# A change to a kernel

A Trainium2 kernel in raw Bass. Each change is traced through the code before it is run; then its result is given, and at the end why.

## The inputs

The reference program's inputs, by name, type and shape:

~~~text
x: float32 [50000, 256]
src: int32 [12500]
dst: int32 [12500]
L0_gnn_W: float32 [256, 8, 32]
L0_gnn_att_src: float32 [8, 32]
L0_gnn_att_dst: float32 [8, 32]
L0_gnn_bias: float32 [256]
L1_gnn_thetas: float32 [3, 256, 256]
L1_gnn_phis: float32 [3, 256, 256]
L1_gnn_gammas: float32 [3, 256]
L1_gnn_betas: float32 [3, 256]
~~~

## The kernel

This version passes the check below. Parts that the changes do not touch are left out, as marked.

~~~python
from contextlib import ExitStack
import struct
import concourse.bass as bass
from concourse import mybir
from concourse.alu_op_type import AluOpType as ALU
ACT = mybir.ActivationFunctionType
AX = mybir.AxisListType
F32 = mybir.dt.float32
I32 = mybir.dt.int32
P = 128
N = 50000
E = 12500
D = 256
H = 8
HD = D // H
L = 3
G = 4
SUP = G * P
NS = -(-E // SUP)
EP = NS * SUP
NC = EP // P
EPS = 1e-5
SLOPE = 0.2
BIG = 1e30
SKIP = 65536
ZERO_SLOT = EP - 1
assert E < EP and EP < P * P and N < SKIP
MID = 25000
UP = 24872
DOWN = 57895
PAD_ID = 57384
PAD_KEY = struct.unpack("<f", struct.pack("<I", ((PAD_ID - UP) << 16) | PAD_ID))[0]
IDP = 125
IDC = E // IDP
assert IDP * IDC == E and MID - UP >= 128 and DOWN - N < SKIP // 2 + DOWN
NB = P // H
BQ = EP // NB
assert NB * BQ == EP
# ... lines 39 to 45 stand in the diff
assert ROOT * ROOT == D
def gnn(nc, x, src, dst, w, att_src, att_dst, bias, theta_t, phi_t, gammas, betas, out):
    ctx = ExitStack()
    with ctx:
        def sem(name):
            return ctx.enter_context(nc.semaphore(name))
        def sb(name, shape, dt=F32):
            return ctx.enter_context(nc.sbuf_tensor(name, shape, dt))
        same_dram = nc.dram_tensor("same", (EP,), F32).ap()
        next_dram = nc.dram_tensor("next_same", (EP,), F32).ap()
        neg_dram = nc.dram_tensor("not_same", (EP,), F32).ap()
        end_dram = nc.dram_tensor("last_of", (EP,), F32).ap()
        slot_dram = nc.dram_tensor("slot_of", (P * (-(-N // P)), 1), I32).ap()
        score_dram = nc.dram_tensor("scores", (H, EP), F32).ap()
        alpha_dram = nc.dram_tensor("alphas", (H, EP), F32).ap()
        xd_dram = nc.dram_tensor("x_dst", (EP, D), F32).ap()
        x1_dram = nc.dram_tensor("x1", (N, D), F32).ap()
# ... lines 63 to 69 stand in the diff
            return arena[0:rows, lo:lo + n]
        ident = sb("ident", [P, P])
        shift_down = sb("shift_down", [P, P])
# ... lines 73 to 79 stand in the diff
        w_sb = sb("w_sb", [P, 2, D])
        v_att = sb("v_att", [P, 2, 2, H])
        gb = sb("gb", [P, 2, L, 2])
        eps_b = sb("eps_b", [P, 1])
        idx = sb("idx", [P, 6, NC], I32)
        slot_of_pos = sb("slot_of_pos", [P, NC], I32)
        slot = sb("slot", [P, NC], I32)
        D_DST, S_SRC, D_SRC, S_DST, D_END, S_END = range(6)
        ps = ctx.enter_context(nc.psum_tensor("ps", [P, 8, 512], F32))
        bank = [ps[:, i, :] for i in range(8)]
        s_const = sem("const")
        s_key_pad = sem("key_pad")
        s_ids = sem("ids")
        s_params = sem("params")
        s_bias = sem("bias")
        s_signs = sem("signs")
        s_sign_col = sem("sign_col")
        s_keys = sem("keys")
        s_sort = sem("sort")
        s_sort_turned = sem("sort_turned")
        s_decoded = sem("decoded")
        s_edge_cols = sem("edge_cols")
        s_masks = sem("masks")
        s_masks_stored = sem("masks_stored")
        s_lists = sem("lists")
        s_lists_turned = sem("lists_turned")
        s_idx = sem("idx")
        s_weights = sem("weights")
        s_theta = sem("theta")
        s_phi = sem("phi")
        s_slot_init = sem("slot_init")
# ... lines 111 to 113 left out
        s_pre_x = [sem(f"pre_x_{b}") for b in range(PRE_RING)]
# ... lines 115 to 121 left out
        s_pre_stored = [sem(f"pre_stored_{b}") for b in range(PRE_RING)]
        s_row_got = [sem("row_got_0"), sem("row_got_1")]
        s_row_turned = sem("row_turned")
        s_row_kept = sem("row_kept")
        s_xd_stored = [sem("xd_stored_0"), sem("xd_stored_1")]
        s_logits = sem("logits")
        s_score = sem("score")
        s_score_stored = [sem("score_stored_0"), sem("score_stored_1")]
        s_h_done = sem("h_done")
# ... lines 131 to 134 left out
        s_soft = sem("soft")
        s_soft_flags = sem("soft_flags")
# ... lines 137 to 143 left out
        s_num = sem("num")
        s_num_turned = sem("num_turned")
# ... lines 146 to 158 left out
        s_conv_kept = sem("conv_kept")
        s_near_kept = sem("near_kept")
        s_far_got = [sem(f"far_got_{b}") for b in range(3)]
        s_far_done = sem("far_done")
        s_near_done = sem("near_done")
        s_conv_scan = sem("conv_scan")
        s_conv_summed = sem("conv_summed")
        s_conv_ends = sem("conv_ends")
        s_conv_squared = sem("conv_squared")
        s_agg_turned = sem("agg_turned")
        s_agg_kept = sem("agg_kept")
        s_agg_stored = [sem("agg_stored_0"), sem("agg_stored_1")]
        s_agg_ready = sem("agg_ready")
        s_bn_steps = sem("bn_steps")
        s_bn_std = sem("bn_std")
        s_bn_var = sem("bn_var")
        s_bn_ready = sem("bn_ready")
        s_c_steps = sem("c_steps")
        s_c_turned = sem("c_turned")
        s_state = sem("state")
        s_state_c = sem("state_c")
        s_fin_rows = sem("fin_rows")
        s_fin_x = [sem("fin_x_0"), sem("fin_x_1")]
        s_fin_sum = sem("fin_sum")
        s_fin_put = [sem("fin_put_0"), sem("fin_put_1")]
        s_fin_done = sem("fin_done")
        s_dense_x = [sem(f"dense_x_{b}") for b in range(DENSE_RING)]
        s_dense_y = sem("dense_y")
        s_dense_squares = sem("dense_squares")
        s_dense_std = sem("dense_std")
        s_dense_newton = sem("dense_newton")
# ... lines 190 to 229 stand in the diff
        carry_col = sb("carry_col", [P, 2])
        MR = 3
# ... lines 232 to 238 stand in the diff
        inv1 = sb("inv1", [P, 2, G])
        step1 = sb("step1", [P, G])
        shift1 = sb("shift1", [P, 2, G])
        RC = 3
        conv_in = part_of(0, 6144).rearrange("p (b a g f) -> p b a g f", b=RC, a=2, g=G)
        far_t = part_of(6144, 2048).rearrange("p (b j q) -> p b j q", b=2, j=2)
        near_t = part_of(8192, 2048).rearrange("p (b j q) -> p b j q", b=2, j=2)
        agg_rows = part_of(10240, 2048).rearrange("p (b g f) -> p b g f", b=2, g=G)
# ... lines 247 to 255 stand in the diff
        bn_scale = sb("bn_scale", [P, 2])
        bn_shift = sb("bn_shift", [P, 2])
        y_tile = part_of(0, DENSE_RING * PR * D).rearrange("p (b r f) -> p b r f", b=DENSE_RING, r=PR)
        fin_x = part_of(10240, 2048).rearrange("p (b g f) -> p b g f", b=2, g=G)
        fin_rows = part_of(12288, 2048).rearrange("p (b g f) -> p b g f", b=2, g=G)
        fin_t = part_of(14336, 2048).rearrange("p (b j q) -> p b j q", b=2, j=2)
        unused = part_of(16384, PR * D).rearrange("p (r f) -> p r f", r=PR)
        c_rows = part_of(18944, D)
        cvec = sb("cvec", [P, 2])
        cmean = sb("cmean", [P, 2])
        cmat = part_of(19200, P)
        msq = sb("msq", [P, DENSE_RING, PR])
        def in_steps(stages, count):
            for s in range(count + max(lag for lag, _ in stages)):
                for lag, f in stages:
                    if 0 <= s - lag < count:
                        f(s - lag)
        def node_rows(g):
            if g == PG:
                return slice(PG * P * PR, N), PTAIL, 1
            return slice(g * P * PR, (g + 1) * P * PR), P, PR
        def setup_pool(pl):
            pl.memset(sort_buf[0], PAD_KEY).then_inc(s_key_pad, 1)
            pl.memset(ident[:, :], 0.0).then_inc(s_const, 1)
            pl.memset(signs[:, :, :], 1.0).then_inc(s_const, 1)
            pl.wait_ge(s_const, 2)
            pl.affine_select(out=ident[:, :], in_=ident[:, :], compare_op=ALU.not_equal, fill=1.0, base=0,
                             pattern=[[-1, P]], channel_multiplier=1).then_inc(s_const, 1)
            def flip(k, period, lo, hi):
                pl.memset(signs[:, k, :].rearrange("p (a b) -> p a b", b=period)[:, :, lo:hi], -1.0).then_inc(s_signs, 1)
            flip(0, 2, 1, 2)
# ... lines 287 to 293 left out
            pl.memset(slot_fill, ZERO_SLOT).then_inc(s_const, 1)
# ... lines 295 to 307 left out
        def setup_sync(sp):
            for k, ids in enumerate((dst, src)):
                sp.dma_start(ids_i[0:IDP, k, :], ids[0:E].rearrange("(p q) -> p q", q=IDC)).then_inc(s_ids, 16)
            sp.dma_start(rbias[:, :], bias.partition_broadcast(P)).then_inc(s_bias, 16)
            sp.dma_start(w_sb[:, :, :], w.rearrange("(k p) n -> p k n", p=P)).then_inc(s_params, 16)
            sp.dma_start(att[:, 0, :], att_src.partition_broadcast(P)).then_inc(s_params, 16)
            sp.dma_start(att[:, 1, :], att_dst.partition_broadcast(P)).then_inc(s_params, 16)
# ... lines 315 to 319 left out
            sp.dma_start(slot_dram.rearrange("(p r) c -> p (r c)", p=P), slot_fill).then_inc(s_slot_init, 16)
        PARAMS = 6 * 16
        def keys_dve(v):
# ... lines 323 to 330 left out
            i, f, m, top, ti = (a[0:IDP, :, :] for a in (ids_i, ids_f, id_sel, id_top, id_top_i))
# ... lines 332 to 338 left out
            keys = sort_buf[0].bitcast(I32).rearrange("p (k q) -> p k q", k=2)
            for k in range(2):
                s(v.tensor_tensor(keys[0:IDP, k, 0:IDC], ti[:, k, :], i[:, 1 - k, :], ALU.bitwise_or))
        turned_keys = [bank[5][:, 0:2 * P], bank[6][:, 0:2 * P]]
        def sort_dve(v):
# ... lines 344 to 349 left out
            def flip_free(k):
                nonlocal n
                a = sort_buf[cur].rearrange("p (l q) -> p l q", l=2)
                v.tensor_tensor(a, a, signs[:, k, :].unsqueeze(1).to_broadcast([P, 2, P]), ALU.mult).then_inc(s_sort, 1)
                n += 1
                done()
            def flip_partition(k):
                nonlocal n
                v.tensor_scalar(sort_buf[cur], sort_buf[cur], sign_col[:, k:k + 1], None, ALU.mult).then_inc(s_sort, 1)
                n += 1
                done()
            def exchange(source, bit):
                nonlocal n, cur
                a = source.rearrange("p (x t b) -> p x t b", t=2, b=1 << bit)
                o = sort_buf[1 - cur].rearrange("p (x t b) -> p x t b", t=2, b=1 << bit)
# ... lines 365 to 369 left out
            def exchange_turned(source, bit):
                nonlocal n, cur
                a = source.rearrange("p (x t b) -> p x t b", t=2, b=1 << bit)
                c = sort_buf[cur].rearrange("p (x t b) -> p x t b", t=2, b=1 << bit)
                o = sort_buf[1 - cur].rearrange("p (x t b) -> p x t b", t=2, b=1 << bit)
# ... lines 375 to 383 left out
            for k in range(1, 7):
                for bit in range(k - 1, -1, -1):
                    exchange(sort_buf[cur], bit)
# ... lines 387 to 392 left out
            for bit in range(6, -1, -1):
                exchange(sort_buf[cur], bit)
            for k in range(8, 15):
# ... lines 396 to 399 left out
                for bit in range(k - 9, -1, -1):
                    exchange(sort_buf[cur], bit)
# ... lines 402 to 404 left out
                for bit in range(5, -1, -1):
                    exchange(sort_buf[cur], bit)
# ... lines 407 to 424 left out
        def sort_pe(pe):
            pe.wait_ge(s_const, 3)
            pe.wait_ge(s_signs, SIGNS)
            for c, k in enumerate((0, 2, 3, 4, 5, 6, 7, 8)):
                pe.transpose(bank[7][:, c:c + 1], signs[0:1, k, :], ident[0:1, 0:1]).then_inc(s_sign_col, 1)
            for i, (n, cur) in enumerate(SORT_MARKS):
                pe.wait_ge(s_sort, n)
                for k in range(2):
                    pe.transpose(turned_keys[i % 2][:, k * P:(k + 1) * P], sort_buf[cur][:, k * P:(k + 1) * P], ident[:, :]).then_inc(s_sort_turned, 1)
        def lists_dve(v):
            keys = sort_buf[SORTED].bitcast(I32)
# ... lines 436 to 441 left out
            s(v.tensor_scalar(low_i, keys, 0xFFFF, None, ALU.bitwise_and))
            s(v.tensor_scalar(top_i, keys, 16, 0xFFFF, ALU.logical_shift_right, ALU.bitwise_and))
            s(v.tensor_copy(low_f.rearrange("p k q -> p (k q)"), low_i))
            s(v.tensor_copy(top_f, top_i))
            s(v.tensor_scalar(top_sel, top_f, float(SKIP // 2), None, ALU.is_ge))
            s(v.tensor_scalar(top_add, top_f, -2.0, float(DOWN - UP), ALU.mult, ALU.add))
            s(v.tensor_tensor(top_add, top_add, top_sel, ALU.mult))
            s(v.scalar_tensor_tensor(ext[:, :, 1:P + 1], top_f.rearrange("p (k q) -> p k q", k=2), float(UP + 1),
                                     top_add.rearrange("p (k q) -> p k q", k=2), ALU.add, ALU.add))
            v.wait_ge(s_edge_cols, 2)
            s(v.tensor_copy(ext[:, :, 0], bank[7][:, 8:10]))
            s(v.tensor_copy(ext[:, :, P + 1], bank[7][:, 10:12]))
            s(v.tensor_tensor(cont, ext[:, :, 1:P + 2], ext[:, :, 0:P + 1], ALU.is_equal))
            v.scalar_tensor_tensor(end_id, cont[:, :, 1:P + 1], float(SKIP), ext[:, :, 1:P + 1], ALU.mult, ALU.add).then_inc(s_lists, 1)
            v.tensor_scalar(s_mask[:, 0, :], cont[:, 1, 0:P], BIG, -BIG, ALU.mult, ALU.add).then_inc(s_masks, 1)
            v.tensor_scalar(s_mask[:, 1, :], cont[:, 1, 1:P + 1], -1.0, 1.0, ALU.mult, ALU.add).then_inc(s_masks, 1)
            v.wait_ge(s_lists_turned, 6)
            quad = bank[0].rearrange("p (i q) -> p i q", q=P)
            v.tensor_scalar(idx[:, D_DST:S_SRC + 1, :], quad[:, 0:2, 0:NC], -1.0, float(N - 1), ALU.add, ALU.min).then_inc(s_idx, 1)
            v.tensor_scalar(idx[:, D_SRC:S_DST + 1, :], quad[:, 2:4, 0:NC], float(N - 1), None, ALU.min).then_inc(s_idx, 1)
            v.tensor_scalar(idx[:, D_END:S_END + 1, :], bank[1].rearrange("p (i q) -> p i q", q=P)[:, 0:2, 0:NC], -1.0, None, ALU.add).then_inc(s_idx, 1)
        def lists_pe(pe):
            pe.wait_ge(s_const, CONST)
            pe.wait_ge(s_decoded, 8)
            pe.matmul(bank[7][:, 8:10], shift_down[:, :], ext[:, :, P], start=True, stop=True).then_inc(s_edge_cols, 1)
            pe.matmul(bank[7][:, 10:12], shift_up[:, :], ext[:, :, 1], start=True, stop=True).then_inc(s_edge_cols, 1)
            for k in range(2):
                pe.transpose(bank[0][:, k * P:(k + 1) * P], ext[:, k, 1:P + 1], ident[:, :]).then_inc(s_lists_turned, 1)
            for k in range(2):
                pe.transpose(bank[0][:, (2 + k) * P:(3 + k) * P], low_f[:, k, :], ident[:, :]).then_inc(s_lists_turned, 1)
            pe.wait_ge(s_lists, 1)
            for k in range(2):
                pe.transpose(bank[1][:, k * P:(k + 1) * P], end_id[:, k, :], ident[:, :]).then_inc(s_lists_turned, 1)
        def lists_sync(sp):
# ... lines 476 to 478 left out
            put(same_dram, cont[0:NC, 0, 0:P])
            put(next_dram, cont[0:NC, 0, 1:P + 1])
            sp.wait_ge(s_masks, 2)
            put(neg_dram, s_mask[0:NC, 0, :])
            put(end_dram, s_mask[0:NC, 1, :])
            sp.wait_ge(s_masks_stored, 64)
        def soft_masks_sync(sp):
# ... lines 486 to 488 left out
            for flat, tile in ((same_dram, sm), (next_dram, nx)):
                for h in range(H):
                    sp.dma_start(tile[h * NB:(h + 1) * NB, :], flat.rearrange("(b q) -> b q", q=BQ)).then_inc(s_soft_in, 16)
        def weights_dve(v):
# ... lines 493 to 499 left out
            for a in range(2):
                for k in range(2):
                    s(v.tensor_tensor(watt, w_sb[:, k, :], att[:, a, :], ALU.mult))
                    s(v.tensor_reduce(v_att[:, a, k, :], watt.rearrange("p (h d) -> p h d", h=H), AX.X, ALU.add))
        def slots_pool(pl):
            pl.wait_ge(s_idx, 3)
            pl.wait_ge(s_slot_init, 16)
            for c in range(NC):
                pl.indirect_dma_start(slot_dram[:, :], bass.IndirectOffsetOnAxis(ap=idx[:, S_END, c:c + 1], axis=0),
                                      slot_of_pos[:, c:c + 1], None, bounds_check=N - 1, oob_is_err=False).then_inc(s_slot_put, 16)
# ... lines 510 to 513 left out
        def pre_load(a, g):
            rows, p, r = node_rows(g)
            b, u = g % PRE_RING, g // PRE_RING
            if u:
                a.wait_ge(s_pre_stored[b], 16 * u)
            a.dma_start(pre[0:p, b, 0:r, :], x[rows, :].rearrange("(p r) f -> p r f", r=r)).then_inc(s_pre_x[b], 16)
        def pre_store(a, g):
            rows, p, r = node_rows(g)
            b = g % PRE_RING
            a.wait_ge(s_pre_normed, g + 1)
            a.dma_start(x1_dram[rows, :].rearrange("(p r) f -> p r f", r=r), pre[0:p, b, 0:r, :]).then_inc(s_pre_stored[b], 16)
# ... lines 525 to 528 left out
        def pre_stats(v, g):
            rows, p, r = node_rows(g)
            b, u, e = g % PRE_RING, g // PRE_RING, g % 2
# ... lines 532 to 550 left out
        def pre_finish(v, g):
            rows, p, r = node_rows(g)
            b, e = g % PRE_RING, g % 2
            i, d, var = inv[0:p, b, 0:r], step[0:p, 0:r], mv[0:p, e, 0:r, 1]
            v.wait_ge(s_pre_std, g + 1)
            if g >= PRE_RING:
                v.wait_ge(s_pre_normed, g - PRE_RING + 1)
# ... lines 558 to 565 left out
            v.scalar_tensor_tensor(shift[0:p, b, 0:r], mv[0:p, e, 0:r, 0], -1.0, i, ALU.mult, ALU.mult).then_inc(s_pre_shift, 1)
            v.wait_ge(s_pre_shift, g + 1)
        def pre_norm(a, g):
            rows, p, r = node_rows(g)
            b = g % PRE_RING
            a.wait_ge(s_pre_shift, g + 1)
            for n in range(r):
                o = pre[0:p, b, n, :]
                m = a.activation(o, o, ACT.Identity, scale=inv[0:p, b, n:n + 1], bias=shift[0:p, b, n:n + 1])
            m.then_inc(s_pre_normed, 1)
        def gat_pool(pl):
            pl.wait_ge(s_idx, 3)
            for t in range(NS):
                par = t % 2
                if t > 1:
                    pl.wait_ge(s_row_turned, 4 * (t - 1))
                    pl.wait_ge(s_xd_stored[par], 16 * (t // 2))
# ... lines 583 to 586 left out
        def gat_pe(pe):
# ... lines 588 to 598 left out
            def products(t):
# ... lines 600 to 606 left out
                m.then_inc(s_logits, 1)
                for j in range(2):
                    if t:
                        pe.wait_ge(s_h_kept, 2 * t - 1 + j)
                    for k in range(2):
                        m = pe.matmul(bank[5 + j], w_sb[:, k, j * P:(j + 1) * P], turned[:, par, 0, k, :], start=(k == 0), stop=(k == 1))
                    m.then_inc(s_h_done, 1)
            in_steps([(0, turn), (1, products)], NS)
        def gat_keep(a, t):
            par = t % 2
            if t > 1:
                a.wait_ge(s_logits, t - 1)
                a.wait_ge(s_h_done, 2 * (t - 1))
            for n in range(4):
                a.wait_ge(s_row_turned, 4 * t + n + 1)
                a.activation(turned[:, par, 1 - n // 2, n % 2, :], bank[n], ACT.Copy).then_inc(s_row_kept, 1)
        def gat_keep_h(a, t):
            for j in range(2):
                a.wait_ge(s_h_done, 2 * t + j + 1)
                a.activation(h_big[:, t, j, :], bank[5 + j], ACT.Identity, bias=bias_t[:, j:j + 1]).then_inc(s_h_kept, 1)
        def gat_score(v, t):
            par = t % 2
            v.wait_ge(s_logits, t + 1)
            if t > 1:
                v.wait_ge(s_score_stored[par], 16 * (t // 2))
            v.tensor_copy(score[:, par, :], bank[4][0:H, :]).then_inc(s_score, 1)
        def xd_store(sp, t):
            sp.wait_ge(s_row_got[t % 2], 128 * (t // 2 + 1))
            sp.dma_start(xd_dram[t * SUP:(t + 1) * SUP, :].rearrange("(g p) f -> p g f", p=P), rows_in[:, t % 2, 1, :, :]).then_inc(s_xd_stored[t % 2], 16)
        def score_store(sp, t):
            sp.wait_ge(s_score, t + 1)
# ... lines 638 to 643 stand in the diff
            v.tensor_reduce(soft_col[:, 3:4], nx, AX.X, ALU.min).then_inc(s_soft_flags, 1)
            v.wait_ge(s_soft_flags, 4)
            v.tensor_scalar(soft_col[:, 0:2], soft_col[:, 2:4], BIG, -BIG, ALU.mult, ALU.add).then_inc(s_soft_flags, 1)
            v.wait_ge(s_soft_flags, 5)
        def soft_flags_pe(pe):
            pe.wait_ge(s_soft_flags, 5)
            for k in range(4):
                pe.transpose(bank[7][0:1, k * P:(k + 1) * P], soft_col[:, k:k + 1], ident[:, :]).then_inc(s_soft_rows, 1)
        def soft_rows_dve(v):
            v.wait_ge(s_soft_rows, 4)
            v.tensor_copy(soft_row[:, :, :], bank[7][0:1, :].rearrange("p (k q) -> p k q", k=4)).then_inc(s_soft_flags, 1)
            v.wait_ge(s_soft_flags, 6)
# ... lines 656 to 661 stand in the diff
            v.tensor_tensor_scan(bw[:, ::-1], gate_n[:, ::-1], value[:, ::-1], first[1], fold, step_no).then_inc(s_soft, 1)
        def soft_carry_pe(pe, at, rows_before, cols_before):
            pe.wait_ge(s_soft, at + 2)
            pe.transpose(bank[7][0:1, 0:P], fw[:, BQ - 1:BQ], ident[:, :]).then_inc(s_soft_rows, 1)
            pe.transpose(bank[7][0:1, P:2 * P], bw[:, 0:1], ident[:, :]).then_inc(s_soft_rows, 1)
            pe.wait_ge(s_soft, at + 4)
            pe.transpose(bank[7][:, 256:257], carry_row[:, 0, 0:P], ident[0:1, 0:1]).then_inc(s_soft_cols, 1)
            pe.transpose(bank[7][:, 257:258], carry_row[:, 1, 1:P + 1], ident[0:1, 0:1]).then_inc(s_soft_cols, 1)
        def soft_carry_dve(v, at, rows_before, cols_before, fold, merge, gate):
            v.wait_ge(s_soft_rows, rows_before + 2)
            v.tensor_tensor_scan(carry_row[:, 0, 1:P + 1], soft_row[:, gate, :], bank[7][0:1, 0:P], 0.0, fold, merge).then_inc(s_soft, 1)
            v.tensor_tensor_scan(carry_row[:, 1, 0:P][:, ::-1], soft_row[:, gate + 1, :][:, ::-1], bank[7][0:1, P:2 * P][:, ::-1],
                                 0.0, fold, merge).then_inc(s_soft, 1)
        def soft_cols_dve(v, at, cols_before):
            v.wait_ge(s_soft_cols, cols_before + 2)
            v.tensor_copy(carry_col[:, :], bank[7][:, 256:258]).then_inc(s_soft, 1)
            v.wait_ge(s_soft, at + 5)
        def soft_max_1(v):
            v.wait_ge(s_scores_in, 16)
            v.scalar_tensor_tensor(sc, sc, SLOPE, sc, ALU.mult, ALU.max).then_inc(s_leaky, 1)
            v.wait_ge(s_leaky, 1)
            soft_scans(v, ALU.max, ALU.add, neg_s, neg_n, sc, (-BIG, -BIG))
        def soft_max_2(v):
            soft_carry_dve(v, 0, 4, 0, ALU.add, ALU.max, 0)
        def soft_max_3(v):
            soft_cols_dve(v, 0, 0)
            soft_scans(v, ALU.max, ALU.add, neg_s, neg_n, sc, (carry_col[:, 0:1], carry_col[:, 1:2]))
            v.wait_ge(s_soft, 7)
            v.tensor_tensor(fw, fw, bw, ALU.max).then_inc(s_soft, 1)
            v.wait_ge(s_soft, 8)
            v.tensor_tensor(sc, sc, fw, ALU.subtract).then_inc(s_soft, 1)
        def soft_exp_act(a):
            a.wait_ge(s_soft, 9)
            a.activation(sc, sc, ACT.Exp).then_inc(s_soft_exp, 1)
        def soft_sum_1(v):
            v.wait_ge(s_soft_exp, 1)
            v.wait_ge(s_soft, 9)
            soft_scans(v, ALU.add, ALU.mult, sm, nx, sc, (0.0, 0.0))
        def soft_sum_2(v):
            soft_carry_dve(v, 9, 6, 2, ALU.mult, ALU.add, 2)
        def soft_sum_3(v):
            soft_cols_dve(v, 9, 2)
            soft_scans(v, ALU.add, ALU.mult, sm, nx, sc, (carry_col[:, 0:1], carry_col[:, 1:2]))
            v.wait_ge(s_soft, 16)
            v.tensor_tensor(fw, fw, sc, ALU.subtract).then_inc(s_soft, 1)
            v.wait_ge(s_soft, 17)
            v.scalar_tensor_tensor(fw, fw, 1e-16, bw, ALU.add, ALU.add).then_inc(s_soft, 1)
            v.wait_ge(s_soft, 18)
            v.reciprocal(bw, fw).then_inc(s_soft, 1)
            v.wait_ge(s_soft, 19)
            v.tensor_tensor(sc, sc, bw, ALU.mult).then_inc(s_alpha, 1)
        def alpha_sync(sp):
# ... lines 714 to 721 stand in the diff
                sp.wait_ge(s_logits, NS)
                sp.wait_ge(s_h_done, 2 * NS)
            if t >= MR:
                sp.wait_ge(s_num, 2 * (t - MR) + 2)
            for j in range(2):
                sp.dma_start(al[:, b, j, :], alpha_dram[4 * j:4 * j + 4, t * SUP:(t + 1) * SUP].unsqueeze(1).to_broadcast([4, HD, SUP])).then_inc(s_msg_in[b], 16)
            sp.dma_start(same_b[:, b, :], same_dram[t * SUP:(t + 1) * SUP].partition_broadcast(P)).then_inc(s_msg_in[b], 16)
            if t >= MR:
                sp.wait_ge(s_x1_sum, t - MR + 1)
            sp.dma_start(xd[:, b, :, :], xd_dram[t * SUP:(t + 1) * SUP, :].rearrange("(g p) f -> p g f", p=P)).then_inc(s_msg_in[b], 16)
        MSG_IN = 4 * 16
        def msg_dve(v):
            v.wait_ge(s_h_kept, 2 * NS)
            def sums(t):
                par, b = t % 2, t % MR
                v.wait_ge(s_msg_in[b], MSG_IN * (t // MR + 1))
                v.tensor_tensor(al[:, b, :, :], al[:, b, :, :], h_big[:, t, :, :], ALU.mult).then_inc(s_msg, 1)
                v.wait_ge(s_msg, t + 1)
                if t > 1:
# ... lines 741 to 746 stand in the diff
            def rows(t):
                par = t % 2
                v.wait_ge(s_num_turned, t + 1)
                v.scalar_tensor_tensor(x1_big[:, t, :, :], ps[:, 2 * par:2 * par + 2, :].rearrange("p b (s f) -> p (b s) f", f=D), 0.0,
                                       xd[:, t % MR, :, :], ALU.max, ALU.add).then_inc(s_x1_sum, 1)
                v.wait_ge(s_x1_sum, t + 1)
                for n in range(G):
                    m = v.bn_stats(stat1[:, par, n, :], x1_big[:, t, n, :])
                m.then_inc(s_x1_stat, 1)
                v.wait_ge(s_x1_stat, t + 1)
                if t > 1:
                    v.wait_ge(s_x1_std, t - 1)
                for n in range(G):
                    m = v.bn_aggr(mv1[:, par, n, :], stat1[:, par, n, :])
                m.then_inc(s_x1_mv, 1)
            def finish(t):
                par = t % 2
                i, d, var = inv1[:, par, :], step1[:, :], mv1[:, par, :, 1]
                v.wait_ge(s_x1_std, t + 1)
                if t > 1:
                    v.wait_ge(s_x1_normed, t - 1)
                v.reciprocal(i, std1[:, par, :]).then_inc(s_x1_newton, 1)
                v.wait_ge(s_x1_newton, 4 * t + 1)
                v.scalar_tensor_tensor(d, i, -0.5, i, ALU.mult, ALU.mult).then_inc(s_x1_newton, 1)
                v.wait_ge(s_x1_newton, 4 * t + 2)
                v.scalar_tensor_tensor(d, var, EPS, d, ALU.add, ALU.mult).then_inc(s_x1_newton, 1)
                v.wait_ge(s_x1_newton, 4 * t + 3)
                v.scalar_tensor_tensor(i, d, 1.5, i, ALU.add, ALU.mult).then_inc(s_x1_newton, 1)
                v.wait_ge(s_x1_newton, 4 * t + 4)
                v.scalar_tensor_tensor(shift1[:, par, :], mv1[:, par, :, 0], -1.0, i, ALU.mult, ALU.mult).then_inc(s_x1_shift, 1)
                v.wait_ge(s_x1_shift, t + 1)
            in_steps([(2, finish), (0, sums), (1, rows)], NS)
        def msg_pe(pe):
            pe.wait_ge(s_h_kept, 2 * NS)
            def turn(t):
# ... lines 782 to 785 left out
                for g in range(G):
                    for j in range(2):
                        m = pe.transpose(bank[2 * par + g // 2][:, (g % 2) * D + j * P:(g % 2) * D + (j + 1) * P],
                                         num[:, par, j, g * P:(g + 1) * P], ident[:, :])
                m.then_inc(s_num_turned, 1)
# ... lines 791 to 803 left out
                    m = a.activation(o, o, ACT.Identity, scale=inv1[:, par, n:n + 1], bias=shift1[:, par, n:n + 1])
                m.then_inc(s_x1_normed, 1)
            in_steps([(0, stds), (1, normed)], NS)
        def x1_pool(pl):
            for b in range(PRE_RING):
                pl.wait_ge(s_pre_stored[b], 16 * len(range(b, PG + 1, PRE_RING)))
            for t in range(NS):
                pl.wait_ge(s_x1_normed, t + 1)
                for g in range(G):
                    pl.indirect_dma_start(x1_dram[:, :], bass.IndirectOffsetOnAxis(ap=idx[:, D_END, t * G + g:t * G + g + 1], axis=0),
                                          x1_big[:, t, g, :], None, bounds_check=N - 1, oob_is_err=False).then_inc(s_x1_put, 16)
            pl.wait_ge(s_x1_put, 16 * NC)
        def theta_sync(sp):
            for l in range(L):
                sp.dma_start(thp[:, l, 0, :, :], theta_t[l].rearrange("(k p) n -> p k n", p=P)).then_inc(s_theta, 16)
                sp.dma_start(thp[:, l, 1, :, :], phi_t[l].rearrange("(k p) n -> p k n", p=P)).then_inc(s_theta, 16)
        def theta_dve(v):
            v.wait_ge(s_theta, 2 * L * 16)
            for l in range(L):
                v.tensor_tensor(thp[:, l, 1, :, :], thp[:, l, 1, :, :], thp[:, l, 0, :, :], ALU.subtract).then_inc(s_phi, 1)
        turn_bank = [bank[0], bank[1]]
        far_bank = [bank[2], bank[3]]
        near_bank = [bank[4], bank[5]]
        row_bank = [bank[6], bank[7]]
        def half(j, t):
            return h_big[:, t, j, :]
        def turns_before(l, t):
            return 4 * t if l == 0 else 4 * NS + 2 * NS * (l - 1) + 2 * t
        def tiles_before(par, l, t):
            return l * (NS // 2 + 1 - par) + t // 2
        def ring_before(b, l, t):
            return l * len(range(b, NS, RC)) + t // RC
# ... lines 836 to 842 stand in the diff
                sp.dma_start(mask_n[:, t % 2, :], end_dram[t * SUP:(t + 1) * SUP].partition_broadcast(P)).then_inc(s_conv_mask[t % 2], 16)
            def keep_near(t):
                b = t % RC
                sp.wait_ge(s_conv_got[b], 128 * (t // RC + 1))
                sp.dma_start(x1s_dram[t * SUP:(t + 1) * SUP, :].rearrange("(g p) f -> p g f", p=P), conv_in[:, b, 0, :, :]).then_inc(s_x1s_stored[b], 16)
            def store(t):
                sp.wait_ge(s_agg_kept, 2 * (l * NS + t) + 2)
                sp.dma_start(agg_dram[l][t * SUP:(t + 1) * SUP, :].rearrange("(g p) f -> p g f", p=P), agg_rows[:, t % 2, :, :]).then_inc(s_agg_stored[t % 2], 16)
            in_steps([(0, masks)] + ([(1, keep_near)] if l == 0 else []) + ([(3, store)] if l < L - 1 else []), NS)
            if l < L - 1:
                for par in range(2):
                    sp.wait_ge(s_agg_stored[par], 16 * tiles_before(par, l + 1, 0))
                sp.sem_inc(s_agg_ready, 1)
            if l == 0:
                for b in range(RC):
                    sp.wait_ge(s_x1s_stored[b], 16 * len(range(b, NS, RC)))
                sp.sem_inc(s_x1s_ready, 1)
        def first_pool(pl):
            for t in range(NS):
                b = t % RC
                if t >= RC:
                    pl.wait_ge(s_x1s_stored[b], 16 * (t // RC))
                    pl.wait_ge(s_conv_turned, turns_before(0, t - RC + 1))
                for a, k in ((1, S_DST), (0, S_SRC)):
                    for g in range(G):
                        pl.indirect_dma_start(conv_in[:, b, a, g, :], None, x1_dram[:, :],
                                              bass.IndirectOffsetOnAxis(ap=idx[:, k, t * G + g:t * G + g + 1], axis=0)).then_inc(s_conv_got[b], 16)
        def later_pool(pl, l):
            pl.wait_ge(s_agg_ready, l)
            if l == 1:
                pl.wait_ge(s_x1s_ready, 1)
# ... lines 874 to 880 left out
        def conv_pe(pe, l):
            if l == 0:
                pe.wait_ge(s_phi, L)
# ... lines 884 to 898 left out
            def products(t):
                tl, par = l * NS + t, t % 2
                for j in range(2):
# ... lines 902 to 904 left out
                    for k in range(2):
                        m = pe.matmul(far_bank[j], thp[:, l, 0, k, j * P:(j + 1) * P], far_t[:, par, k, :], start=(k == 0), stop=(k == 1))
                    m.then_inc(s_far_done, 1)
                for j in range(2):
# ... lines 909 to 914 left out
                    for k in range(2):
                        m = pe.matmul(near_bank[j], thp[:, l, 1, k, j * P:(j + 1) * P], near_t[:, par, k, :], start=(k == 0), stop=(k == 1))
# ... lines 917 to 927 left out
            in_steps([(0, turn), (1, products)] + ([(2, rows)] if l < L - 1 else []), NS)
        def conv_act(a, l):
# ... lines 930 to 961 left out
            in_steps([(0, keep), (2, squares)] + ([(3, keep_rows)] if l < L - 1 else []), NS)
        def conv_dve(v, l):
            for t in range(NS):
                tl, par = l * NS + t, t % 2
                v.wait_ge(s_conv_mask[par], 32 * (tiles_before(par, l, t) + 1))
                for j in range(2):
                    v.wait_ge(s_far_done, 2 * tl + j + 1)
                    initial = runmax[:, 1 - par, j, SUP - 1:SUP] if t else 0.0
                    v.tensor_tensor_scan(runmax[:, par, j, :], mask[:, par, :], far_bank[j], initial, ALU.add, ALU.max).then_inc(s_conv_scan, 1)
# ... lines 971 to 974 left out
                for j in range(2):
                    v.wait_ge(s_conv_summed, 2 * tl + j + 1)
                    v.scalar_tensor_tensor(half(j, t), summed[:, j, :], 0.0, mask_n[:, par, :], ALU.max, ALU.mult,
# ... lines 978 to 980 left out
        def norm_dve(v, l):
# ... lines 982 to 989 left out
            s(v.tensor_scalar(bn[:, 0:2, :], tot[:, :, :], 1.0 / N, None, ALU.mult))
# ... lines 991 to 1026 left out
        def final_sync(sp):
            sp.wait_ge(s_conv_squared, 2 * NS * L)
# ... lines 1029 to 1033 left out
        def final_act(a):
            a.wait_ge(s_bn_ready, L)
# ... lines 1036 to 1066 left out
        def final_pool(pl):
            for t in range(NS):
                par = t % 2
                pl.wait_ge(s_fin_sum, t + 1)
                for g in range(G):
                    pl.indirect_dma_start(x1_dram[:, :], bass.IndirectOffsetOnAxis(ap=idx[:, S_END, t * G + g:t * G + g + 1], axis=0),
                                          fin_rows[:, par, g, :], None, bounds_check=N - 1, oob_is_err=False).then_inc(s_fin_put[par], 16)
# ... lines 1074 to 1076 left out
        def dense_sync(sp):
# ... lines 1078 to 1089 left out
            in_steps([(DENSE_RING - 1, store), (0, load)], PG + 1)
            for b in range(DENSE_RING):
                sp.wait_ge(s_dense_stored[b], 16 * len(range(b, PG + 1, DENSE_RING)))
        def dense_dve(v):
# ... lines 1094 to 1099 left out
            def normed(g):
                rows, p, r = node_rows(g)
                b = g % DENSE_RING
                i, d, var = inv[0:p, g % 2, 0:r], step[0:p, 0:r], msq[0:p, b, 0:r]
# ... lines 1104 to 1112 left out
                for n in range(r):
                    o = y_tile[0:p, b, n, :]
                    m = v.tensor_scalar(o, o, inv[0:p, g % 2, n:n + 1], None, ALU.mult)
                m.then_inc(s_dense_normed, 1)
            in_steps([(0, add), (1, normed)], PG + 1)
        def dense_act(a):
            for g in range(PG + 1):
# ... lines 1120 to 1133 left out
        EARLY = NS
        @block.sync
        def _(sp):
# ... lines 1137 to 1148 left out
            for l in range(L):
# ... lines 1150 to 1153 left out
        def _(pool):
# ... lines 1155 to 1159 left out
            for l in range(1, L):
# ... lines 1161 to 1163 left out
        def _(act):
            for g in range(PRE_RING):
# ... lines 1166 to 1168 left out
            def pre_turnover(g):
                pre_norm(act, g)
                pre_store(act, g)
                if 1 <= g and g - 1 + PRE_RING <= PG:
                    pre_load(act, g - 1 + PRE_RING)
            for s in range(NS + 2):
                if s < NS:
                    gat_keep(act, s)
                if 1 <= s <= NS:
                    gat_keep_h(act, s - 1)
                    pre_std(act, s - 1)
                if 2 <= s:
                    pre_turnover(s - 2)
            for g in range(EARLY, PG + 1):
                if g == EARLY + 2:
                    soft_exp_act(act)
                pre_std(act, g)
                pre_turnover(g)
            msg_act(act)
            for l in range(L):
                conv_act(act, l)
                norm_act(act, l)
            final_act(act)
            dense_act(act)
        @block.vector
        def _(dve):
            rbias_dve(dve)
            keys_dve(dve)
            sort_dve(dve)
            lists_dve(dve)
            weights_dve(dve)
            for t in range(NS):
                gat_score(dve, t)
# ... lines 1202 to 1211 stand in the diff
                pre_stats(dve, g)
                g += 1
            soft_max_1(dve)
            one_group()
            soft_max_2(dve)
            one_group()
            soft_max_3(dve)
            one_group()
            soft_sum_1(dve)
            one_group()
            soft_sum_2(dve)
            one_group()
            soft_sum_3(dve)
            while g <= PG:
                one_group()
            pre_finish(dve, PG)
            theta_dve(dve)
            msg_dve(dve)
            for l in range(L):
                conv_dve(dve, l)
                norm_dve(dve, l)
            last_state_dve(dve)
            final_dve(dve)
            dense_dve(dve)
        @block.tensor
        def _(pe):
            sort_pe(pe)
            lists_pe(pe)
            gat_pe(pe)
            soft_flags_pe(pe)
            soft_carry_pe(pe, 0, 4, 0)
            soft_carry_pe(pe, 9, 6, 2)
            msg_pe(pe)
            for l in range(L):
# ... lines 1246 to 1248 left out
def layout(x, src, dst, L0_gnn_W, L0_gnn_att_src, L0_gnn_att_dst, L0_gnn_bias,
           L1_gnn_thetas, L1_gnn_phis, L1_gnn_gammas, L1_gnn_betas):
    import numpy as np
    by_feature = lambda a: np.ascontiguousarray(np.asarray(a).reshape(L, 2, P).transpose(2, 0, 1))
# ... lines 1253 to 1260 left out
def kernel(x, src, dst, L0_gnn_W, L0_gnn_att_src, L0_gnn_att_dst, L0_gnn_bias,
# ... lines 1262 to 1269 left out
    out = nc.dram_tensor("out", (N, D), F32, kind="ExternalOutput").ap()
# ... lines 1271 to 1273 left out
~~~

## The check

Each version is built for the chip and then run in the instruction-level simulator with its race detector on. The run must end, and the outputs must be finite and agree with the reference within bounds. A version can fail by a data race, a semaphore race, a deadlock, NaN or inf, wrong values, a read of memory that it has not written, or a refusal by the build. The simulator fills memory that was never written with NaN and refuses most reads of bytes that still belong to an earlier tile.

## Change 1, to the kernel above

~~~diff
--- before.py
+++ after.py
@@ -39,7 +39,7 @@
 PR = 10
 PG = N // (P * PR)
 PTAIL = N - PG * P * PR
-PRE_RING = 3
+PRE_RING = 4
 assert 0 < PTAIL <= P
 DENSE_RING = 4
 ROOT = 16
@@ -63,7 +63,7 @@
         x1s_dram = nc.dram_tensor("x1_src", (EP, D), F32).ap()
         agg_dram = [nc.dram_tensor(f"agg{l}", (EP, D), F32).ap() for l in range(L - 1)]
         big = sb("big", [P, NS * 2 * SUP])
-        ARENA = 21472
+        ARENA = 21504
         arena = sb("arena", [P, ARENA])
         def part_of(lo, n, rows=P):
             assert lo + n <= ARENA
@@ -73,7 +73,6 @@
         shift_up = sb("shift_up", [P, P])
         center = sb("center", [P, 2, D])
         ones = sb("ones", [P, P])
-        signs = part_of(0, 9 * P).rearrange("p (k q) -> p k q", k=9)
         sign_col = sb("sign_col", [P, 8])
         rbias = sb("rbias", [P, D])
         bias_t = sb("bias_t", [P, 2])
@@ -190,40 +189,41 @@
         s_dense_normed = sem("dense_normed")
         s_dense_stored = [sem(f"dense_stored_{b}") for b in range(DENSE_RING)]
         block = ctx.enter_context(nc.Block())
-        SORT = 15872
-        ids_i = part_of(SORT, 2 * IDC).bitcast(I32).rearrange("p (k q) -> p k q", k=2)
-        ids_f = part_of(SORT + 200, 2 * IDC).rearrange("p (k q) -> p k q", k=2)
-        id_sel = part_of(SORT + 400, 2 * IDC).rearrange("p (k q) -> p k q", k=2)
-        id_top = part_of(SORT + 600, 2 * IDC).rearrange("p (k q) -> p k q", k=2)
-        id_top_i = part_of(SORT + 800, 2 * IDC).bitcast(I32).rearrange("p (k q) -> p k q", k=2)
-        sort_buf = [part_of(SORT + 1000 + 256 * i, 256) for i in range(2)]
-        low_i = part_of(SORT + 1512, 256).bitcast(I32)
-        top_i = part_of(SORT + 1768, 256).bitcast(I32)
-        top_f = part_of(SORT + 2024, 256)
-        top_sel = part_of(SORT + 2280, 256)
-        top_add = part_of(SORT + 2536, 256)
-        ext = part_of(SORT + 2792, 260).rearrange("p (k q) -> p k q", k=2)
-        cont = part_of(SORT + 3052, 258).rearrange("p (k q) -> p k q", k=2)
-        low_f = part_of(SORT + 3310, 256).rearrange("p (k q) -> p k q", k=2)
-        end_id = part_of(SORT + 3566, 256).rearrange("p (k q) -> p k q", k=2)
-        s_mask = part_of(SORT + 3822, 256).rearrange("p (k q) -> p k q", k=2)
-        slot_fill = part_of(SORT + 4078, -(-N // P)).bitcast(I32)
-        att = part_of(SORT + 4480, 512).rearrange("p (a f) -> p a f", a=2)
-        watt = part_of(SORT + 4992, 256)
+        ids_i = part_of(0, 2 * IDC).bitcast(I32).rearrange("p (k q) -> p k q", k=2)
+        ids_f = part_of(200, 2 * IDC).rearrange("p (k q) -> p k q", k=2)
+        id_sel = part_of(400, 2 * IDC).rearrange("p (k q) -> p k q", k=2)
+        id_top = part_of(600, 2 * IDC).rearrange("p (k q) -> p k q", k=2)
+        id_top_i = part_of(800, 2 * IDC).bitcast(I32).rearrange("p (k q) -> p k q", k=2)
+        sort_buf = [part_of(1000 + 256 * i, 256) for i in range(2)]
+        low_i = part_of(1512, 256).bitcast(I32)
+        top_i = part_of(1768, 256).bitcast(I32)
+        top_f = part_of(2024, 256)
+        top_sel = part_of(2280, 256)
+        top_add = part_of(2536, 256)
+        ext = part_of(2792, 260).rearrange("p (k q) -> p k q", k=2)
+        low_f = part_of(3052, 256).rearrange("p (k q) -> p k q", k=2)
+        signs = part_of(3308, 9 * P).rearrange("p (k q) -> p k q", k=9)
+        LISTS = 18432
+        cont = part_of(LISTS, 258).rearrange("p (k q) -> p k q", k=2)
+        end_id = part_of(LISTS + 258, 256).rearrange("p (k q) -> p k q", k=2)
+        s_mask = part_of(LISTS + 514, 256).rearrange("p (k q) -> p k q", k=2)
+        slot_fill = part_of(LISTS + 770, -(-N // P)).bitcast(I32)
+        att = part_of(LISTS + 1161, 512).rearrange("p (a f) -> p a f", a=2)
+        watt = part_of(LISTS + 1673, 256)
         rows_in = part_of(0, 4096).rearrange("p (b a g f) -> p b a g f", b=2, a=2, g=G)
         turned = part_of(4096, 4096).rearrange("p (b a j q) -> p b a j q", b=2, a=2, j=2)
         pre = part_of(8192, PRE_RING * PR * D).rearrange("p (b r f) -> p b r f", b=PRE_RING, r=PR)
         stat = sb("stat", [P, 2, PR, 6])
         mv = sb("mv", [P, 2, PR, 2])
         std = sb("std", [P, 2, PR])
-        inv = sb("inv", [P, 3, PR])
+        inv = sb("inv", [P, PRE_RING, PR])
         step = sb("step", [P, PR])
-        shift = sb("shift", [P, 3, PR])
+        shift = sb("shift", [P, PRE_RING, PR])
         score = sb("score", [H, 2, SUP])
         h_big = big[:, :].rearrange("p (t j q) -> p t j q", t=NS, j=2)
         x1_big = big[:, :].rearrange("p (t g f) -> p t g f", t=NS, g=G)
-        soft = [part_of(SORT + i * BQ, BQ) for i in range(7)]
-        sc, sm, nx, neg_s, neg_n, fw, bw = soft
+        sm, nx = [part_of(LISTS + i * BQ, BQ) for i in range(2)]
+        sc, neg_s, neg_n, fw, bw = [part_of(i * BQ, BQ) for i in range(5)]
         soft_col = sb("soft_col", [P, 4])
         soft_row = sb("soft_row", [1, 4, P])
         carry_row = sb("carry_row", [1, 2, P + 1])
@@ -232,7 +232,7 @@
         al = part_of(0, MR * 1024).rearrange("p (b j q) -> p b j q", b=MR, j=2)
         xd = part_of(3072, MR * 1024).rearrange("p (b g f) -> p b g f", b=MR, g=G)
         same_b = part_of(6144, MR * 512).rearrange("p (b q) -> p b q", b=MR)
-        num = part_of(18944, 2048).rearrange("p (b j q) -> p b j q", b=2, j=2)
+        num = part_of(8192, 2048).rearrange("p (b j q) -> p b j q", b=2, j=2)
         stat1 = sb("stat1", [P, 2, G, 6])
         mv1 = sb("mv1", [P, 2, G, 2])
         std1 = sb("std1", [P, 2, G])
@@ -247,9 +247,9 @@
         runmax = part_of(12288, 2048).rearrange("p (b j q) -> p b j q", b=2, j=2)
         summed = part_of(14336, 1024).rearrange("p (j q) -> p j q", j=2)
         sq = part_of(15360, 512)
-        thp = part_of(15872, 3072).rearrange("p (l a k f) -> p l a k f", l=L, a=2, k=2)
-        mask = part_of(18944, 1024).rearrange("p (b q) -> p b q", b=2)
-        mask_n = part_of(19968, 1024).rearrange("p (b q) -> p b q", b=2)
+        thp = part_of(18432, 3072).rearrange("p (l a k f) -> p l a k f", l=L, a=2, k=2)
+        mask = part_of(15872, 1024).rearrange("p (b q) -> p b q", b=2)
+        mask_n = part_of(16896, 1024).rearrange("p (b q) -> p b q", b=2)
         part = sb("part", [P, 2, 2, NS])
         tot = sb("tot", [P, 2, 2])
         bn = sb("bn", [P, 5, 2])
@@ -638,6 +638,8 @@
             sp.dma_start(score_dram[:, t * SUP:(t + 1) * SUP], score[:, t % 2, :]).then_inc(s_score_stored[t % 2], 16)
         def soft_flags_dve(v):
             v.wait_ge(s_soft_in, 2 * H * 16)
+            for par in range(2):
+                v.wait_ge(s_xd_stored[par], 16 * (NS // 2 + 1 - par))
             v.tensor_scalar(neg_s, sm, BIG, -BIG, ALU.mult, ALU.add).then_inc(s_soft_flags, 1)
             v.tensor_scalar(neg_n, nx, BIG, -BIG, ALU.mult, ALU.add).then_inc(s_soft_flags, 1)
             v.tensor_reduce(soft_col[:, 2:3], sm, AX.X, ALU.min).then_inc(s_soft_flags, 1)
@@ -656,6 +658,8 @@
         def soft_in_sync(sp):
             for par in range(2):
                 sp.wait_ge(s_score_stored[par], 16 * (NS // 2 + 1 - par))
+            for par in range(2):
+                sp.wait_ge(s_xd_stored[par], 16 * (NS // 2 + 1 - par))
             sp.dma_start(sc, score_dram.rearrange("h (b q) -> (h b) q", q=BQ)).then_inc(s_scores_in, 16)
         def soft_scans(v, step_no, fold, gate_s, gate_n, value, first):
             v.tensor_tensor_scan(fw, gate_s, value, first[0], fold, step_no).then_inc(s_soft, 1)
@@ -714,8 +718,6 @@
             sp.wait_ge(s_alpha, 1)
             sp.dma_start(alpha_dram.rearrange("h (b q) -> (h b) q", q=BQ), sc).then_inc(s_alpha_stored, 16)
             sp.wait_ge(s_alpha_stored, 16)
-            for par in range(2):
-                sp.wait_ge(s_xd_stored[par], 16 * (NS // 2 + 1 - par))
         def msg_load(sp, t):
             b = t % MR
             if t == 0:
@@ -741,6 +743,8 @@
                     v.wait_ge(s_num_turned, t - 1)
                 if t:
                     v.wait_ge(s_num, 2 * t)
+                else:
+                    v.wait_ge(s_pre_stored[0], 16 * len(range(0, PG + 1, PRE_RING)))
                 for j in range(2):
                     v.tensor_tensor_scan(num[:, par, j, :], same_b[:, b, :], al[:, b, j, :],
                                          num[:, 1 - par, j, SUP - 1:SUP] if t else 0.0, ALU.mult, ALU.add).then_inc(s_num, 1)
@@ -836,7 +840,8 @@
         def conv_sync(sp, l):
             def masks(t):
                 if l == 0 and t == 0:
-                    sp.wait_ge(s_num_turned, NS)
+                    for k in range(PRE_RING):
+                        sp.wait_ge(s_pre_stored[k], 16 * len(range(k, PG + 1, PRE_RING)))
                 if l or t > 1:
                     sp.wait_ge(s_conv_ends, 2 * (l * NS + max(t - 1, 0)))
                 sp.dma_start(mask[:, t % 2, :], neg_dram[t * SUP:(t + 1) * SUP].partition_broadcast(P)).then_inc(s_conv_mask[t % 2], 16)
@@ -1202,10 +1207,9 @@
                 if t:
                     pre_finish(dve, t - 1)
                 pre_stats(dve, t)
-                if t == 5:
-                    soft_flags_dve(dve)
+            g = EARLY
+            soft_flags_dve(dve)
             soft_rows_dve(dve)
-            g = EARLY
             def one_group():
                 nonlocal g
                 pre_finish(dve, g - 1)
~~~

### Trace

1. Hunks in diff order.
- `PRE_RING` 3→4: length of the `pre` ring and of `s_pre_x`, `s_pre_stored`.
- `ARENA` 21472→21504.
- `signs` leaves offset 0; the sort buffers move from 15872 to 0..4460; `cont`, `end_id`, `s_mask`, `slot_fill`, `att`, `watt` move to `LISTS` = 18432.
- `inv`, `shift` get 4 slots. `sm`, `nx` sit at LISTS; `sc`, `neg_s`, `neg_n`, `fw`, `bw` at 0..4000.
- `num` moves to 8192; `thp` to 18432; `mask`, `mask_n` to 15872..17920.
- `soft_flags_dve` and `soft_in_sync` gain `s_xd_stored` waits; `alpha_sync` loses its own.
- `sums(0)` gains a wait on `s_pre_stored[0]`; `masks(0)` swaps `s_num_turned` for all `s_pre_stored`.
- `soft_flags_dve` moves from t == 5 to after the gat loop.

2. Numbers. NS = 25, EP = 12800, NC = 100, BQ = 800, PG = 39, PTAIL = 80, giving 40 groups. `pre` covers 8192 + 4·2560 = 18432, exactly up to LISTS. In LISTS: cont 18432..18690, end_id ..18946, s_mask ..19202, slot_fill (391) ..19593, att ..20105, watt ..20361. At the low end: ext ends at 3052, low_f at 3308, signs at 4460. `thp` ends at 21504, equal to ARENA. No two buffers alive together in setup overlap, and every `part_of` assertion holds.

3. Does SBUF still fit? big 102400 B and arena 86016 B make 188416. The constants through `slot` are about 10588, stat to score 5176, the soft rows 3104, the x1 stats 368, and part to msq 648. The total is about 208300 B. The Trainium skill (SBUF page) gives about 208 KiB usable, 212992 B. Growth is 128 + 80 B, so it fits. Two more semaphores are taken, one in `s_pre_x` and one in `s_pre_stored`.

4. Initial `pre_load` of groups 0..3 writes 8192..18432 with no wait. Does anything in setup use that range? By step 2 nothing does: the sort area ends at 4460 and the list area begins at 18432.

5. The gathers write rows_in 0..4096 over the sort area. `gat_pool` begins with `pl.wait_ge(s_idx, 3)`. Those DVE increments follow `v.wait_ge(s_lists_turned, 6)`, which covers PE reads of ext, low_f and end_id, and `s_edge_cols` 2 covers the matmuls. `signs` is read by DVE's flips and by PE's sign-column transposes, both before the sorted keys exist. The part of `signs` at 4096..4460 lies under `turned`, written by ACT only after `s_row_turned`, hence after a gather. These are ordered.

6. Ring of 4. ACT loads g−1+4 in turnover g. At g = 1 group 4 goes to slot 0 and waits `s_pre_stored[0]` ≥ 16, the store of group 0, issued in turnover 0. At the middle g = 20, group 23 goes to slot 3 and waits 16·5; groups 3,7,11,15,19 have been stored. At the last, g = 36 loads group 39 into slot 3, waits 16·9; groups 3..35 are nine. DVE's stats(4) needs load 4, which needs `s_pre_shift` 2, given by finish(1) at DVE t = 2. There is no cycle. `inv[..., b, ...]` with b up to 3 now has four slots, and `wait_ge(s_pre_normed, g - PRE_RING + 1)` matches them. std and mv are indexed g % 2, and finish(g) precedes stats(g+2) on DVE regardless of ring length.

7. neg_s 800..1600 and neg_n 1600..2400 lie on rows_in, both a halves. Who still reads them? `xd_store` reads half a = 1; the added waits ask 16·13 for parity 0 and 16·12 for parity 1, matching 13 even and 12 odd tiles. PE reads both halves in turn(t). DVE has passed `gat_score(24)` with `s_logits` ≥ 25, and products(24) comes after turn(24) on PE, whose matmuls complete in order. Gather writes were waited on by the transposes. The move behind the loop is what makes this hold.

8. `sc` is filled by a sync DMA. The `s_score_stored` waits imply score 24, hence logits 25 and all transposes; the added `s_xd_stored` waits cover the stores. fw and bw (2400..4000) are written later on DVE, after `s_scores_in`. Ordered.

9. Could the moved flags deadlock? Sync issues mask loads, xd stores and score stores without needing `s_soft_flags`; PE's `soft_flags_pe` already follows `gat_pe`. ACT reaches `soft_exp_act` at g = 27 after pre_std(26) and turnover(26). DVE before that does finish(24), stats(25), finish(25), stats(26), then soft_max_3 brings `s_soft` to 9. Load 26 was issued in turnover 23. Nothing waits in a ring.

10. `sm` 18432..19232 and `nx` 19232..20032 now lie on cont, end_id, s_mask, slot_fill and most of att. cont and s_mask are closed by `sp.wait_ge(s_masks_stored, 64)`. For slot_fill the store must be complete, and for att `weights_dve` must have read it. `soft_masks_sync` opens with lines 486 to 488, left out, and its call place is left out too. Formerly fw lay over slot_fill, so some completion wait on that store had to exist somewhere on the path. Whether sync holds it, and a wait for the weights, cannot be read here. This remains the one open edge.

11. Removal in `alpha_sync`: xd loads need the xd_dram stores finished. Sync has already waited for both parities in `soft_in_sync`, which must precede alpha. `al` 0..3072 overlaps sc, neg_s, neg_n and fw; `s_alpha` is the last DVE soft operation and `s_alpha_stored` 16 covers the read of sc. Reading alpha_dram forces msg_load after that. thp at 18432 overlaps sm and nx, whose last reads precede `s_alpha`; the old thp lay over sc, so it already had to come after alpha. The call place is unseen.

12. `num` 8192..10240 lies wholly in pre slot 0 (8192..10752). Groups 0,4..36 are ten, and the new wait asks 16·10. It comes before the first scan, and t = 1's slot 9216..10240 is inside the same ring slot. near_t also covers num: its first write follows the x1 gathers, which follow `s_x1_put`, hence `s_x1_normed` 25 and all num transposes.

13. mask and mask_n 15872..17920 lie in pre slot 3. The new loop waits for all four rings, 16·10 each. The dropped `s_num_turned` protected the old overlap with num, which is gone; no other msg buffer reaches 15872. Later, fin_t and `unused` overlap the masks, and c_rows 18944 and cmat 19200 overlap thp. final_sync waits for `s_conv_squared` 150, which depends on every scan and matmul of layer 2, and the last state depends on that layer's norm statistics.

14. Weighing. Each printed overlap closes on a wait or a data chain, and space and counts agree. The riskiest access visible is neg_s and neg_n over rows_in, closed by the new `s_xd_stored` waits together with `gat_score(24)`. The residual risk is the sm and nx load over att and slot_fill in step 10, which would be a data race if the left-out lines do not wait. The forecast is a pass.

Verdict before the run: it passes the check (chance of passing: 77 in 100).

### Result

The version passed the check. It also gave the right result on a Trainium2 chip.

## Why change 1 passed

A near version failed with a data race:

~~~text
RaceCondition: Single-core race (core 0)
WRITE(arena) without proper synchronization with prior op READ(arena) that updates xd_stored_0 to 208, but this WRITE only waited on xd_stored_0 >= 192. The prior op is SDMA packets on HWDGE queue of SP (qSPDynamicHW) engines 0,1,2,3,4,5,6,7,8,9,10,11,12,13,14,15 (#77 on engine 0).
Prior Instruction I-184 :  SP DMACopy wait:S[row_got_0]>=1664 out=[dt.float32@x_dst_set+3145728:[[256, 128], [32768, 4], [1, 256]]] in=[dt.float32@arena_set+1024:[[21504, 128], [256, 4], [1, 256]]] queue=qSPDynamicHW mode=Copy oob_is_err=True cce_op=AluOpType.bypass single_packet=False ant_dge_precooked=True  update:S[xd_stored_0]+=16
[cut]
~~~

From that version to this one:

~~~diff
--- before.py
+++ after.py
@@ -639,6 +639,6 @@
         def soft_flags_dve(v):
             v.wait_ge(s_soft_in, 2 * H * 16)
-            v.wait_ge(s_logits, NS)
-            v.wait_ge(s_h_done, 2 * NS)
+            for par in range(2):
+                v.wait_ge(s_xd_stored[par], 16 * (NS // 2 + 1 - par))
             v.tensor_scalar(neg_s, sm, BIG, -BIG, ALU.mult, ALU.add).then_inc(s_soft_flags, 1)
             v.tensor_scalar(neg_n, nx, BIG, -BIG, ALU.mult, ALU.add).then_inc(s_soft_flags, 1)
@@ -659,5 +659,6 @@
             for par in range(2):
                 sp.wait_ge(s_score_stored[par], 16 * (NS // 2 + 1 - par))
-            sp.wait_ge(s_h_done, 2 * NS)
+            for par in range(2):
+                sp.wait_ge(s_xd_stored[par], 16 * (NS // 2 + 1 - par))
             sp.dma_start(sc, score_dram.rearrange("h (b q) -> (h b) q", q=BQ)).then_inc(s_scores_in, 16)
         def soft_scans(v, step_no, fold, gate_s, gate_n, value, first):
@@ -718,6 +719,4 @@
             sp.dma_start(alpha_dram.rearrange("h (b q) -> (h b) q", q=BQ), sc).then_inc(s_alpha_stored, 16)
             sp.wait_ge(s_alpha_stored, 16)
-            for par in range(2):
-                sp.wait_ge(s_xd_stored[par], 16 * (NS // 2 + 1 - par))
         def msg_load(sp, t):
             b = t % MR
~~~

The tightest spot is `neg_s` (800..1600) and `neg_n` (1600..2400), now lying on `rows_in`. DVE writes them while sync may still be reading half a = 1 of `rows_in` in `xd_store`. `soft_flags_dve` closes this with `v.wait_ge(s_xd_stored[par], 16 * (NS // 2 + 1 - par))`, that is 208 for parity 0 and 192 for parity 1, before either write.

The near version waited there on `s_logits` NS and `s_h_done` 2·NS. Those show that PE is done, not that the store DMA has finished reading. Its message names that store: `row_got_0` ≥ 1664 = 128·13 is tile 24, the output offset 3145728 = 24·512·256, and the source `arena_set+1024` is half a = 1 of slot 0 (1024..2048). The store raises `xd_stored_0` to 208. The writer had only 192 = 16·12, likely inherited from the gather's wait at t = 24. The writing instruction is cut; `neg_s` is the likely first writer, since it overlaps 1024..1600, and `neg_n` overlaps 1600..2048.

The message sets the store's 208 against the 192 that the write had waited for, and the Trainium skill (DMA page) has the rule: a DMA's full completion count shows it has finished, a partial count does not. The same wait before the load of `sc` touches no store source, because `sc` ends at 800.

The trace in hindsight. The forecast was right. Step 7 decided it. Its "The move behind the loop is what makes this hold" is true of PE's reads, which `gat_score(24)` covers, but not of the store's read: the printed difference from the near version holds no such move, so that version had it and still raced; the two `s_xd_stored` waits (208 and 192) cover the store. Step 14 names them correctly.

Step 9 reaches the right end but omits `finish(26)`: ACT's turnover(26) needs `s_pre_shift` 27, given by the `one_group` after `soft_max_3` and before `soft_sum_1`, so no cycle forms.

Steps 10 and 11 rested on left-out lines; 12 leaned on the unprinted order of the Pool calls. The pass settles the doubt over `sm` and `nx` on `att` and `slot_fill` for the simulator; the chip run showed a right result only.

To carry over. When a scratch buffer is moved onto a buffer that a store DMA reads, check that its first writer is ordered after that read, as here by a wait, itself or through a chain of waits, on that DMA's full completion count for every parity; semaphores of compute engines that read the same bytes, but have not waited for the DMA, do not cover it.
